# A change to a kernel

A Trainium2 kernel in raw Bass for eight cores. Each change is traced through the code before it is run; then its result is given, and at the end why.

## The inputs

From the reference program:

~~~python
kernel_name = 'mk_seq_postln_d1_jaxref_1024_0453b4'
def setup_inputs(seed: int = 0):
    np.random.seed(seed)
    _w = jnp.asarray
    def _L0_attn_setup():
        import jax, jax.numpy as jnp
        import numpy as np
        D_MODEL = 1024
        N_HEADS = 16
        D_LATENT = 256
        HEAD_DIM = D_MODEL // N_HEADS
        def apply_rope(x):
            B, T, H, D = x.shape
            inv_freq = 1.0 / 10000.0 ** (jnp.arange(0, D, 2, dtype=jnp.float32) / D)
            t = jnp.arange(T, dtype=jnp.float32)
            freqs = t[:, None] * inv_freq[None, :]
            sin_f = jnp.sin(freqs)[None, :, None, :]
            cos_f = jnp.cos(freqs)[None, :, None, :]
            x1, x2 = jnp.split(x, 2, axis=-1)
            return jnp.concatenate([x1 * cos_f - x2 * sin_f, x1 * sin_f + x2 * cos_f], axis=-1)
        key = jax.random.key(seed)
        ks = jax.random.split(key, 10)
        B, T = (4, 4096)
        s = lambda fan_in: 1.0 / np.sqrt(fan_in)
        return {'x': jax.random.normal(ks[0], (B, T, D_MODEL), dtype=jnp.float32), 'Wq': jax.random.normal(ks[1], (D_MODEL, D_MODEL), dtype=jnp.float32) * s(D_MODEL), 'bq': jnp.zeros((D_MODEL,), jnp.float32), 'Wdown': jax.random.normal(ks[2], (D_MODEL, D_LATENT), dtype=jnp.float32) * s(D_MODEL), 'bdown': jnp.zeros((D_LATENT,), jnp.float32), 'Wup': jax.random.normal(ks[3], (D_LATENT, 2 * D_MODEL), dtype=jnp.float32) * s(D_LATENT), 'bup': jnp.zeros((2 * D_MODEL,), jnp.float32), 'Wout': jax.random.normal(ks[4], (D_MODEL, D_MODEL), dtype=jnp.float32) * s(D_MODEL), 'bout': jnp.zeros((D_MODEL,), jnp.float32)}
    _L0_attn_in = _L0_attn_setup()
    def _L0_ffn_setup():
        import jax, jax.numpy as jnp
        import numpy as np
        DIM = 1024
        HIDDEN = 3072
        SCALE = 1.0 / 127.0
        def _dequant(w_int, dtype):
            return w_int.astype(dtype) * jnp.asarray(SCALE, dtype)
        key = jax.random.key(seed)
        k_x, k_g, k_u, k_d = jax.random.split(key, 4)
        x = jax.random.normal(k_x, (4, 2048, DIM), dtype=jnp.float32)
        w_gate = jax.random.randint(k_g, (HIDDEN, DIM), -127, 128, dtype=jnp.int32)
        w_up = jax.random.randint(k_u, (HIDDEN, DIM), -127, 128, dtype=jnp.int32)
        w_down = jax.random.randint(k_d, (DIM, HIDDEN), -127, 128, dtype=jnp.int32)
        return {'x': x, 'w_gate': w_gate, 'w_up': w_up, 'w_down': w_down}
    _L0_ffn_in = _L0_ffn_setup()
    _d = {
        "L0_attn_x": _L0_attn_in["x"],
        "L0_attn_Wq": _L0_attn_in["Wq"],
        "L0_attn_bq": _L0_attn_in["bq"],
        "L0_attn_Wdown": _L0_attn_in["Wdown"],
        "L0_attn_bdown": _L0_attn_in["bdown"],
        "L0_attn_Wup": _L0_attn_in["Wup"],
        "L0_attn_bup": _L0_attn_in["bup"],
        "L0_attn_Wout": _L0_attn_in["Wout"],
        "L0_attn_bout": _L0_attn_in["bout"],
        "L0_ffn_w_gate": _L0_ffn_in["w_gate"],
        "L0_ffn_w_up": _L0_ffn_in["w_up"],
        "L0_ffn_w_down": _L0_ffn_in["w_down"],
    }
    _x0 = _d["L0_attn_x"]
    _d["L0_attn_x"] = jax.random.normal(jax.random.fold_in(jax.random.key(seed), 1), (4, 8192, 1024), dtype=_x0.dtype)
    del _x0
    return _d
~~~

## The kernel

This version passes the check below. Parts that the changes do not touch are left out, as marked.

~~~python
# ... lines 1 to 4 stand in the diff
from concourse.bass_utils import run_bass_kernel_spmd
F32 = mybir.dt.float32
BF16 = mybir.dt.bfloat16
I32 = mybir.dt.int32
U16 = mybir.dt.uint16
AF = mybir.ActivationFunctionType
ALU = mybir.AluOpType
AX = mybir.AxisListType
NCORES = 8
D = 1024
NH = 16
HD = 64
DL = 256
FF = 3072
TPC = 4096
ST = 512
NST = TPC // ST
XC = D // 128
NCH = TPC // 128
MT = FF // 128
EPS = 1e-5
SCL_FF = 1.0 / (127.0 * 127.0)
EXP_SET = "natural_log_exp_and_others"
SILU_SET = "silu_and_others"
HPOS = ([16, 17, 18, 19] + [12, 13] + [20, 21, 22, 23] + [14, 15] + [8, 9, 10, 11] +
        [0, 1, 2, 3] + [4, 5, 6, 7])
HALVES = [
    ([("lat", 0, 0), ("lat", 1, 0)], [("q", 0, 0), ("v", 0, 0), ("v", 0, 1)]),
    ([("q", 1, 0), ("v", 1, 0), ("v", 1, 1)], [("q", 2, 0), ("q", 3, 0)]),
    ([("q", 4, 0), ("k", 0, 0), ("k", 1, 0)],
     [("v", 2, 0), ("q", 5, 0), ("k", 2, 0), ("v", 2, 1), ("k", 3, 0)]),
# ... lines 36 to 58 stand in the diff
    x_d = nc.dram_tensor("x", [TPC, D], F32, kind="ExternalInput")
    wq_d = nc.dram_tensor("wq", [128, 8192], F32, kind="ExternalInput")
    wdl_d = nc.dram_tensor("wdl", [128, 2048], F32, kind="ExternalInput")
    wupk_d = nc.dram_tensor("wupk", [128, 2048], F32, kind="ExternalInput")
    wupv_d = nc.dram_tensor("wupv", [128, 2048], F32, kind="ExternalInput")
    wout_d = nc.dram_tensor("wout", [128, 8192], F32, kind="ExternalInput")
    wg_d = nc.dram_tensor("wg", [128, 24576], I32, kind="ExternalInput")
    wu_d = nc.dram_tensor("wu", [128, 24576], I32, kind="ExternalInput")
    wdn_d = nc.dram_tensor("wdn", [128, 24576], I32, kind="ExternalInput")
    bias_d = nc.dram_tensor("bias", [128, 48], F32, kind="ExternalInput")
    bv_d = nc.dram_tensor("bv", [128, D], F32, kind="ExternalInput")
    bout_d = nc.dram_tensor("bout", [128, D], F32, kind="ExternalInput")
    id_d = nc.dram_tensor("idm", [128, 128], F32, kind="ExternalInput")
    y_d = nc.dram_tensor("y", [TPC, D], F32, kind="ExternalOutput")
    v_s = nc.dram_tensor("v_s", [NCH, 128, D], BF16)
    x1_s = nc.dram_tensor("x1_s", [TPC, D], BF16)
    x1t_s = nc.dram_tensor("x1t_s", [NST, 128, 4 * D], BF16)
    ctx = contextlib.ExitStack()
    E = ctx.enter_context
    with ctx:
# ... lines 79 to 84 left out
        wdl = sb("wdl", U0 + 16384, 2048, BF16)
        wupk = sb("wupk", U0 + 20480, 2048, BF16)
        wupv = sb("wupv", U0 + 24576, 2048, BF16)
        xT = [sb(f"xT{i}", U0 + 28672 + 8192 * i, 4096, BF16) for i in range(2)]
        lat = sb("lat", U0 + 45056, 1024, BF16)
# ... lines 90 to 103 left out
        V = [sb(f"V{i}", O0 + 12288 + 2048 * i, 1024, BF16) for i in range(2)]
        PT = [sb(f"PT{i}", O0 + 16384 + 4096 * i, 2048, BF16) for i in range(2)]
        avn = [sb(f"avn{i}", O0 + 24576 + 2048 * i, 1024, BF16) for i in range(2)]
        x1 = [sb(f"x1_{i}", O0 + 28672 + 2048 * i, 1024, BF16) for i in range(2)]
        x1t = [sb(f"x1t{i}", O0 + 32768 + 2048 * i, 1024, BF16) for i in range(2)]
        bout = sb("bout_sb", O0 + 36864, 1024, F32)
# ... lines 110 to 117 left out
        rc2 = sb("rc2", O0 + 47808, 32, F32)
        T0 = O0 + 51200
        st6 = [sb(f"st6_{i}", T0 + 64 * i, 12, F32) for i in range(2)]
        mv = [sb(f"mv{i}", T0 + 128 + 32 * i, 2, F32) for i in range(2)]
        rstd = [sb(f"rstd{i}", T0 + 192 + 32 * i, 1, F32) for i in range(2)]
        nmb = [sb(f"nmb{i}", T0 + 256 + 32 * i, 1, F32) for i in range(2)]
        vep = sb("vep", T0 + 320, 1, F32)
        bvt = sb("bvt", T0 + 384, 1024, F32)
        h = sb("h", O0, 12288, BF16)
        x1Tb1 = sb("x1Tb1", O0 + 24576, 4096, BF16)
        x1k = [sb(f"x1k{i}", O0 + 32768 + 2048 * i, 1024, BF16) for i in range(2)]
        r2 = [sb(f"r2_{i}", O0 + 36864 + 4096 * i, 1024, F32) for i in range(3)]
# ... lines 130 to 135 stand in the diff
        PR = [E(nc.psum_tensor(f"PR{i}", [128, 512], F32)) for i in range(3)]
        X = E(nc.psum_tensor("X", [128, 512], F32))
# ... lines 138 to 144 stand in the diff
        d_wg = sem("d_wg")
        d_wu = [sem(f"d_wu{k}") for k in range(8)]
# ... lines 147 to 153 stand in the diff
        p_pr, p_s, p_av, p_wo, p_t = (sem("p_pr"), sem("p_s"), sem("p_av"), sem("p_wo"),
                                      sem("p_t"))
        p_g, p_u, p_dn = sem("p_g"), sem("p_u"), sem("p_dn")
        a_pr, a_s, a_ex, a_av, a_t = (sem("a_pr"), sem("a_s"), sem("a_ex"), sem("a_av"),
                                      sem("a_t"))
        a_sil, a_y = sem("a_sil"), sem("a_y")
        v_z, v_odd = sem("v_z"), sem("v_odd")
        v_pr, v_cp, v_mx, v_sum, v_rc, v_pt = (
            sem("v_pr"), sem("v_cp"), sem("v_mx"), sem("v_sum"), sem("v_rc"), sem("v_pt"))
        v_wo, v_bn, v_mv = sem("v_wo"), sem("v_bn"), sem("v_mv")
        v_h, v_r2, v_bn2, v_mv2 = sem("v_h"), sem("v_r2"), sem("v_bn2"), sem("v_mv2")
        g_xb, g_sub, g_p, g_rs, g_st = (sem("g_xb"), sem("g_sub"), sem("g_p"), sem("g_rs"),
# ... lines 166 to 200 stand in the diff
                        pe.wait_ge(d_wq[a], 16)
                        x3 = x[:, :].rearrange("p (c k f t) -> p c f k t", c=8, k=4, f=2)
                        for e in range(2):
                            for c in range(8):
                                o = a * 1024 + c * 128 + e * 64
                                for hf in range(2):
                                    mm = pe.matmul(
                                        PR[n % 3][64 * hf:64 * hf + 64, 256 * e:256 * e + 256],
                                        wq[:, o:o + 64], x3[:, c, hf],
# ... lines 210 to 216 stand in the diff
                                o = a * 256 + c * 128 + e * 64
                                for hf in range(2):
                                    mm = pe.matmul(
                                        PR[n % 3][64 * hf:64 * hf + 64, 256 * e:256 * e + 256],
                                        wupk[:, o:o + 64], l3[:, c, hf],
# ... lines 222 to 237 stand in the diff
                    if c >= 3:
                        pe.wait_ge(a_av, c - 2)
                    if c >= 4:
                        pe.wait_ge(v_wo, 2 * (c - 3))
                    for g in range(8):
                        col = ck * 1024 + g * 128
                        for hf in range(2):
                            o = ((g // 4) * 2 + hf) * 512 + (g % 4) * 128
                            mm = pe.matmul(S[:, o:o + 128],
                                           Q[st % 2][64 * hf:64 * hf + 64, col:col + 128],
                                           K[st % 2][64 * hf:64 * hf + 64, col:col + 128],
                                           start=True, stop=True)
                    mm.then_inc(p_s, 1)
                def weigh_values(c):
                    pe.wait_ge(v_pt, 4 * (c + 1))
                    pe.wait_ge(d_v[c % 2], 16 * (c // 2 + 1))
# ... lines 254 to 258 left out
                    for g in range(8):
                        for hf in range(2):
                            b = ((g // 4) * 2 + hf) * 4 + g % 4
                            n = hf * 8 + g
                            mm = pe.matmul(S[64 * hf:64 * hf + 64, g * 128:(g + 1) * 128],
                                           V[c % 2][:, n * 64:(n + 1) * 64],
                                           PT[c % 2][:, b * 128:(b + 1) * 128],
                                           start=True, stop=True)
                    mm.then_inc(p_av, 1)
                def project_out(c):
# ... lines 269 to 275 left out
                    for hf in range(2):
                        for j in range(8):
                            mm = pe.matmul(S[:, 1024 + hf * 512:1536 + hf * 512],
# ... lines 279 to 281 left out
                        mm.then_inc(p_wo, 1)
                def turn(c):
# ... lines 284 to 286 left out
                    if c == 0:
                        pe.wait_ge(d_id, 16)
                    xo = X[:, :].bitcast(BF16)
                    for j in range(8):
                        mm = pe.transpose(xo[:, j * 128:(j + 1) * 128],
                                          x1[c % 2][:, j * 128:(j + 1) * 128], ident[:, :])
                    mm.then_inc(p_t, 1)
                def gate_up(n):
                    st, m = n // MT, n % MT
                    x = x1Tb[st % 2][:, :].rearrange("p (k j t) -> p k j t", k=4, j=8)
                    if m == 0:
# ... lines 298 to 305 stand in the diff
                        mm = pe.matmul(PR[2 * n % 3][:, :],
                                       wg[:, m * 1024 + j * 128:m * 1024 + (j + 1) * 128],
                                       x[:, :, j, :], start=(j == 0), stop=(j == 7))
                    mm.then_inc(p_g, 1)
                    if st == 0 and m % 3 == 0:
                        pe.wait_ge(d_wu[m // 3], 48)
                    if n >= 1:
                        pe.wait_ge(a_sil, n)
                    for j in range(8):
                        mm = pe.matmul(PR[(2 * n + 1) % 3][:, :],
                                       wu[:, m * 1024 + j * 128:m * 1024 + (j + 1) * 128],
                                       x[:, :, j, :], start=(j == 0), stop=(j == 7))
                    mm.then_inc(p_u, 1)
                KORD = list(range(9, MT)) + list(range(9))
                def down(n):
                    t, hf = n // 2 % 4, n % 2
                    if n == 0:
                        pe.wait_ge(a_av, NCH)
                        pe.wait_ge(v_wo, 2 * NCH)
                    if n >= 4:
                        pe.wait_ge(v_r2, n - 3)
                    for j, k in enumerate(KORD):
                        if n == 0 and k % 3 == 0:
                            pe.wait_ge(d_wdn[k // 3], 48)
                        if n % 8 == 0:
                            pe.wait_ge(v_h, MT * (n // 8) + max(KORD[:j + 1]) + 1)
                        o = HPOS[k] * 512 + t * 128
                        mm = pe.matmul(DB[n % 4], h[:, o:o + 128],
# ... lines 334 to 343 stand in the diff
                        weigh_values(i - 2)
                    if i >= 3:
                        project_out(i - 3)
                    for u in then:
                        project(*u)
                    if i >= 4:
                        turn(i - 4)
                weigh_values(NCH - 2)
                project_out(NCH - 3)
                gate_up(0)
                turn(NCH - 4)
# ... lines 355 to 364 left out
                for st in range(NST):
# ... lines 366 to 370 left out
            def _(act):
                def evict(n, st, kind, a, b):
                    src = PR[n % 3]
                    act.wait_ge(p_pr, n + 1)
                    if kind == "lat":
                        act.activation(lat[:, a * 512:(a + 1) * 512], src[:, :], AF.Identity,
                                       bias=bdl[:, a:a + 1]).then_inc(a_pr, 1)
                    else:
                        dst, bs = (Q, bq) if kind == "q" else (K, bk)
# ... lines 380 to 385 left out
                        op.then_inc(a_pr, 1)
# ... lines 387 to 400 left out
                def collect(c):
                    act.wait_ge(p_av, c + 1)
# ... lines 403 to 417 left out
                                   AF.Copy).then_inc(a_t, 1)
                def finish_tile(n):
                    act.wait_ge(g_st2, n + 1)
                    act.activation(r2[n % 3][:, :], r2[n % 3][:, :], AF.Identity,
                                   bias=nmb[n % 2][:, :], scale=rstd[n % 2][:, :]
                                   ).then_inc(a_y, 1)
                def silu(n):
                    act.wait_ge(p_g, n + 1)
                    if n >= 2:
                        act.wait_ge(v_h, n - 1)
                    act.activation(sil[n % 2][:, :], PR[2 * n % 3][:, :], AF.Silu,
# ... lines 429 to 440 stand in the diff
                    if i >= 5:
                        turned(i - 5)
# ... lines 443 to 449 stand in the diff
                collect(NCH - 2)
                silu(0)
                turned(NCH - 4)
                collect(NCH - 1)
                silu(1)
                turned(NCH - 3)
                silu(2)
                turned(NCH - 2)
                silu(3)
                silu(4)
                turned(NCH - 1)
                for st in range(NST):
                    for m in range(5 if st == 0 else 0, MT):
                        silu(MT * st + m)
                    for n in range(max(4 * st - 1, 0), 4 * st + 3):
                        finish_tile(n)
                finish_tile(4 * NST - 1)
            @blk.vector
            def _(ve):
                def evict(n, st, kind, a, b):
# ... lines 470 to 478 stand in the diff
                    dst, bs = (Q, bq) if kind == "q" else (K, bk)
                    o = dst[st % 2][:, :].rearrange("p (n g t) -> p g n t", g=16, t=2)
                    b2 = bs[:, 2 * a:2 * a + 2].unsqueeze(2).unsqueeze(3)
                    ve.tensor_tensor(o[:, 2 * a:2 * a + 2],
                                     PR[n % 3][:, :].rearrange("p (g n t) -> p g n t", g=2, t=2),
                                     b2.broadcast_to([128, 2, 128, 2]), ALU.add).then_inc(v_pr, 1)
                def pick_odd(c, b):
                    i_ = S[32 * b:32 * b + 32, :].rearrange("p (n b g t) -> p n b g t",
                                                            b=4, g=16, t=2)
                    o = Sc[c % 2][32 * b:32 * b + 32, :].rearrange("p (n g) -> p n g", g=16)
                    k = odd[32 * b:32 * b + 32, :].rearrange("p (n g) -> p n g", g=16)
# ... lines 490 to 506 left out
                def turn(c, b):
                    if b == 0:
                        ve.wait_ge(g_p, c + 1)
                        if c >= 2:
                            ve.wait_ge(p_av, c - 1)
# ... lines 512 to 529 left out
                        ve.wait_ge(v_wo, 2 * c + hf + 1)
                        ve.bn_stats(st6[0][:, 6 * hf:6 * hf + 6],
                                    x[:, hf * 512:(hf + 1) * 512]).then_inc(v_bn, 1)
                def scale_of(c):
                    ve.wait_ge(v_bn, 2 * (c + 1))
                    if c >= 2:
                        ve.wait_ge(g_st, c - 1)
                    ve.bn_aggr(mv[c % 2][:, :], st6[0][:, :].rearrange("p (a b) -> p a b", b=6)
                               ).then_inc(v_mv, 1)
                ve.memset(PT[0][:, :], 0.0).then_inc(v_z, 1)
                ve.memset(PT[1][:, :], 0.0).then_inc(v_z, 1)
                ve.wait_ge(d_c, 16)
# ... lines 542 to 551 stand in the diff
                        pick_odd(i, 0)
                    if i >= 1:
                        inverse(i - 1)
                    if i >= 0:
                        for b in range(1, 4):
                            pick_odd(i, b)
                    for u in early[:1]:
                        evict(*u)
                    if i >= 0:
                        largest(i)
                    for u in early[1:]:
                        evict(*u)
# ... lines 564 to 574 left out
                    if i % 4 == 1:
# ... lines 576 to 578 left out
                        for u in late:
                            evict(*u)
                    else:
                        for u in late[:1]:
# ... lines 583 to 585 left out
                        for u in late[1:2]:
# ... lines 587 to 589 left out
                        for u in late[2:]:
                            evict(*u)
                def hidden(n):
# ... lines 593 to 595 left out
                    if n == 0:
                        ve.wait_ge(p_av, NCH - 1)
                    elif n == 6:
                        ve.wait_ge(p_av, NCH)
                    elif n == 12:
                        ve.wait_ge(g_x1, NCH - 2)
                    elif n == 16:
                        ve.wait_ge(g_x1, NCH - 1)
                    elif n == 20:
# ... lines 605 to 608 left out
                    ve.tensor_tensor(h[:, o:o + 512], PR[(2 * n + 1) % 3][:, :], sil[n % 2][:, :],
# ... lines 610 to 619 left out
                for hf in range(2):
                    residual(NCH - 2, hf)
                spread(NCH - 2)
                scale_of(NCH - 2)
                hidden(1)
                for hf in range(2):
                    residual(NCH - 1, hf)
                spread(NCH - 1)
                scale_of(NCH - 1)
                for st in range(NST):
                    for m in range(2 if st == 0 else 0, MT):
                        hidden(MT * st + m)
# ... lines 632 to 638 stand in the diff
                        ve.wait_ge(d_x1k[n % 2], 16 * (n // 2 + 1))
                        if n >= 3:
                            ve.wait_ge(d_y[n % 3], 16 * (n // 3))
                        for hf in range(2):
                            ve.wait_ge(p_dn, 2 * n + hf + 1)
                            ve.scalar_tensor_tensor(
                                r[:, hf * 512:(hf + 1) * 512], DB[(2 * n + hf) % 4], SCL_FF,
                                x1k[n % 2][:, hf * 512:(hf + 1) * 512], ALU.mult,
                                ALU.add).then_inc(v_r2, 1)
                            ve.wait_ge(v_r2, 2 * n + hf + 1)
                            if n >= 1 and hf == 0:
                                ve.wait_ge(v_mv2, n)
                            ve.bn_stats(st6[1][:, 6 * hf:6 * hf + 6],
                                        r[:, hf * 512:(hf + 1) * 512]).then_inc(v_bn2, 1)
                        ve.wait_ge(v_bn2, 2 * (n + 1))
                        if n >= 2:
                            ve.wait_ge(g_st2, n - 1)
                        ve.bn_aggr(mv[n % 2][:, :], st6[1][:, :].rearrange("p (a b) -> p a b", b=6)
                                   ).then_inc(v_mv2, 1)
# ... lines 658 to 672 stand in the diff
                            sp.wait_ge(g_x1, c - 2)
                        sp.dma_start(xk[c % 3][:, :], x_d[c * 128:(c + 1) * 128, :]
                                     ).then_inc(d_xk[c % 3], 16)
                    if 0 <= i - 4 < NCH:
                        c = i - 4
                        sp.wait_ge(g_x1, c + 1)
                        sp.dma_start(x1_s[c * 128:(c + 1) * 128, :], x1[c % 2][:, :]
                                     ).then_inc(d_x1[c % 2], 16)
                    if 0 <= i - 5 < NCH:
                        c = i - 5
# ... lines 683 to 699 stand in the diff
                        sp.dma_start(x1Tb0[:, :], x1t_s[0, :, :]).then_inc(d_x1T[0], 16)
                def residual_in(n):
                    if n >= 2:
                        sp.wait_ge(v_r2, 2 * (n - 1))
                    sp.dma_start(x1k[n % 2][:, :], x1_s[n * 128:(n + 1) * 128, :]
                                 ).then_inc(d_x1k[n % 2], 16)
                def tile_out(n):
                    sp.wait_ge(a_y, n + 1)
                    sp.dma_start(y_d[n * 128:(n + 1) * 128, :], r2[n % 3][:, :]
                                 ).then_inc(d_y[n % 3], 16)
                for b in range(2):
                    sp.wait_ge(d_x1[b], 16 * (NCH // 2))
                    sp.wait_ge(d_x1t[b], 16 * (NCH // 2))
                sp.wait_ge(p_t, NCH)
                for st in range(NST):
                    if st + 1 < NST:
                        if st:
                            sp.wait_ge(p_u, MT * st)
                        sp.dma_start(x1Tb[(st + 1) % 2][:, :], x1t_s[st + 1, :, :]
                                     ).then_inc(d_x1T[(st + 1) % 2], 16)
                    residual_in(4 * st)
                    residual_in(4 * st + 1)
                    if st:
                        tile_out(4 * st - 1)
                    for t in range(3):
                        if t < 2:
                            residual_in(4 * st + t + 2)
                        tile_out(4 * st + t)
                tile_out(4 * NST - 1)
                for b in range(3):
                    sp.wait_ge(d_y[b], 16 * ((4 * NST - b + 2) // 3))
            @blk.gpsimd
# ... lines 732 to 758 stand in the diff
                gp.wait_ge(d_bo, 16)
                def add_bias(c):
                    gp.wait_ge(d_xk[c % 3], 16 * (c // 3 + 1))
                    gp.tensor_tensor(xk[c % 3][:, :], xk[c % 3][:, :], bout[:, :],
                                     ALU.add).then_inc(g_xb, 1)
                def probs(c):
                    e4 = Eb[:, :].rearrange("p (n g) -> p n g", g=16).unsqueeze(3)
                    r4 = rc2[:, :].rearrange("p (n e) -> p n e", e=2).unsqueeze(2)
                    gp.wait_ge(v_rc, c + 1)
                    gp.tensor_tensor(rc2[:, :].rearrange("p (n e) -> p n e", e=2),
                                     rc[:, :].unsqueeze(2).broadcast_to([128, 16, 2]),
                                     par.unsqueeze(1).broadcast_to([128, 16, 2]),
# ... lines 771 to 784 left out
                                     ALU.subtract).then_inc(g_sub, 1)
                def scale_of(c):
                    m = mv[c % 2]
                    gp.wait_ge(v_mv, c + 1)
                    if c >= 2:
                        gp.wait_ge(g_x1, c - 1)
                    gp.tensor_tensor(vep[:, :], m[:, 1:2], eps, ALU.add).then_inc(g_ve, 1)
                    gp.wait_ge(g_ve, c + 1)
                    gp.tensor_tensor(rstd[c % 2][:, :], vep[:, :], mhalf, ALU.pow).then_inc(g_rs, 1)
                    gp.wait_ge(g_rs, c + 1)
                    gp.tensor_scalar(nmb[c % 2][:, :], m[:, 0:1], rstd[c % 2][:, :], -1.0, ALU.mult,
# ... lines 796 to 801 stand in the diff
                    gp.tensor_scalar(x1[c % 2][:, :], xk[c % 3][:, :], rstd[c % 2][:, :],
                                     nmb[c % 2][:, :], ALU.mult, ALU.add).then_inc(g_x1, 1)
                for i in range(NCH):
                    if i % 4 == 0 and i // 4 + 2 < NST:
                        load_x(i // 4 + 2)
                    if i >= 1:
                        probs(i - 1)
                    if i >= 4:
                        scale_of(i - 4)
                        normalise(i - 4)
                    subtract(i)
                    if i >= 2:
                        add_bias(i - 2)
                    if 2 <= i < 26:
                        m = i - 2
# ... lines 817 to 824 stand in the diff
                scale_of(NCH - 4)
                normalise(NCH - 4)
                add_bias(NCH - 2)
                load_up(4)
                add_bias(NCH - 1)
                load_up(5)
                scale_of(NCH - 3)
                normalise(NCH - 3)
                for k in range(6, 8):
                    load_up(k)
                gp.wait_ge(p_s, NCH)
# ... lines 836 to 850 left out
                for n in range(4 * NST):
# ... lines 852 to 871 left out
def kernel(L0_attn_x, L0_attn_Wq, L0_attn_bq, L0_attn_Wdown, L0_attn_bdown,
# ... lines 873 to 899 left out
    common = dict(
        wq=_lhsT_pieces(Wq), wdl=_lhsT_pieces(Wd), wupk=_lhsT_pieces(Wuk),
        wupv=_rows(Wuv), wout=_rows(Wo),
# ... lines 903 to 906 left out
        bout=np.ascontiguousarray(np.broadcast_to(bo, (128, D))),
# ... lines 908 to 910 left out
    for i in range(NCORES):
# ... lines 912 to 914 left out
        m["xt"] = np.ascontiguousarray(
            xc.reshape(NST, ST, XC, 128).transpose(0, 3, 2, 1).reshape(NST, 128, XC * ST))
        in_maps.append(m)
    nc = build_nc()
    res = run_bass_kernel_spmd(nc, in_maps, core_ids=list(range(NCORES)))
# ... lines 920 to 923 left out
~~~

## The check

Each version is built for the chip and then run in the instruction-level simulator with its race detector on. The run must end, and the outputs must be finite and agree with the reference within bounds. A version can fail by a data race, a semaphore race, a deadlock, NaN or inf, wrong values, a read of memory that it has not written, or a refusal by the build. The simulator fills memory that was never written with NaN and refuses most reads of bytes that still belong to an earlier tile.

## Change 1, to the kernel above

~~~diff
--- before.py
+++ after.py
@@ -1,4 +1,5 @@
 import contextlib
+import itertools
 import numpy as np
 import concourse.bass as bass
 import concourse.mybir as mybir
@@ -36,23 +37,48 @@
     ([("q", 6, 0), ("k", 4, 0), ("k", 5, 0)],
      [("k", 6, 0), ("q", 7, 0), ("k", 7, 0), ("v", 3, 0), ("v", 3, 1)]),
 ]
-QTR = [first + then for first, then in HALVES]
-USES = [u for quarter in QTR for u in quarter]
-NU = len(USES)
-QBASE = [sum(len(x) for x in QTR[:k]) for k in range(4)]
-def on_act(kind, a):
-    return kind == "lat" or (kind == "q" and a != 3) or (kind == "k" and a not in (3, 6))
-def on_dve(kind, a):
-    return not on_act(kind, a)
-ABEF = [sum(on_act(u[0], u[1]) for u in USES[:n]) for n in range(NU + 1)]
-VBEF = [sum(on_dve(u[0], u[1]) for u in USES[:n]) for n in range(NU + 1)]
-def a_through(n):
-    return (n // NU) * ABEF[NU] + ABEF[n % NU + 1]
-def v_through(n):
-    return (n // NU) * VBEF[NU] + VBEF[n % NU + 1]
-LAST_Q = max(n for n, u in enumerate(USES) if u[0] in "qk")
+HEADS = ([("lat", 0, 0), ("lat", 1, 0)] + [("k", a, 0) for a in range(8)] +
+         [("q", a, 0) for a in range(8)])
+VALUES = [("v", a, b) for a in range(4) for b in range(2)]
+def slots():
+    plan, n = {}, 0
+    for i in range(-1, NCH):
+        st = i // 4 + 1
+        first, then = [], []
+        if i == -1:
+            first = [(0,) + u for u in HEADS]
+        elif i == 0:
+            first = [(0,) + u for u in VALUES] + [(1,) + u for u in HALVES[0][0]]
+            then = [(1, "q", 0, 0)]
+        elif i == 1:
+            first = [(1, "q", 1, 0)] + [(1, "v", a, b) for a in range(2) for b in range(2)]
+            then = [(1,) + u for u in HALVES[1][1]]
+        elif st < NST:
+            first = [(st,) + u for u in HALVES[i % 4][0]]
+            then = [(st,) + u for u in HALVES[i % 4][1]]
+        k = len(first)
+        numbered = [(n + j,) + u for j, u in enumerate(first + then)]
+        plan[i] = numbered[:k], numbered[k:]
+        n += len(numbered)
+    return plan
+PLAN = slots()
+USES = [u for i in range(-1, NCH) for u in PLAN[i][0] + PLAN[i][1]]
+NUSE = len(USES)
+def on_act(st, kind, a):
+    if kind == "lat":
+        return True
+    if st == 0:
+        return kind != "v" and a % 2 == 0
+    return (kind == "q" and a != 3) or (kind == "k" and a not in (3, 6))
+def on_dve(st, kind, a):
+    return not on_act(st, kind, a)
+ATHRU = list(itertools.accumulate(int(on_act(*u[1:4])) for u in USES))
+VTHRU = list(itertools.accumulate(int(on_dve(*u[1:4])) for u in USES))
+XLAST = [max(u[0] for u in USES if u[1] == st and u[2] in ("lat", "q")) for st in range(NST)]
+LATENT = [max(u[0] for u in USES if u[1] == st and u[2] == "lat") for st in range(NST)]
+QKLAST = [max(u[0] for u in USES if u[1] == st and u[2] in ("q", "k")) for st in range(NST)]
 def use_no(st, kind, a, b=0):
-    return st * NU + USES.index((kind, a, b))
+    return next(u[0] for u in USES if u[1:] == (st, kind, a, b))
 def build_nc():
     nc = bass.Bass("TRN2", target_bir_lowering=False)
     xt_d = nc.dram_tensor("xt", [NST, 128, XC * ST], F32, kind="ExternalInput")
@@ -130,6 +156,8 @@
         sil = [sb(f"sil{i}", O0 + 49152 + 1024 * i, 512, BF16) for i in range(2)]
         x1Tb = [x1Tb0, x1Tb1]
         vtok = [vtok0, vtok1]
+        def values_of(c):
+            return x1[c - 2] if c in (2, 3) else vtok[c % 2]
         bq, bk, bdl = bias[:, 0:16], bias[:, 16:32], bias[:, 32:34]
         par, eps, mhalf = bias[:, 34:36], bias[:, 36:37], bias[:, 37:38]
         S = E(nc.psum_tensor("S", [128, 2048], F32))
@@ -138,7 +166,8 @@
         DB = [S[:, 512 * k:512 * (k + 1)] for k in range(4)]
         def sem(name):
             return E(nc.semaphore(name))
-        d_c, d_xT, d_wdl = sem("d_c"), [sem("d_xT0"), sem("d_xT1")], sem("d_wdl")
+        d_c, d_xT = sem("d_c"), [sem("d_xT0"), sem("d_xT1")]
+        d_wdl = [sem(f"d_wdl{k}") for k in range(2)]
         d_wq = [sem(f"d_wq{m}") for m in range(8)]
         d_wk, d_wv, d_wo, d_bv, d_bo, d_id = (sem("d_wk"), sem("d_wv"), sem("d_wo"), sem("d_bv"),
                                               sem("d_bo"), sem("d_id"))
@@ -147,7 +176,8 @@
         d_wdn = [sem(f"d_wdn{k}") for k in range(8)]
         d_xp = [sem(f"d_xp{k}") for k in range(4)]
         d_xk = [sem(f"d_xk{i}") for i in range(3)]
-        d_vs, d_v = [sem("d_vs0"), sem("d_vs1")], [sem("d_v0"), sem("d_v1")]
+        d_vs = [sem(f"d_vs{k}") for k in range(4)]
+        d_v = [sem("d_v0"), sem("d_v1")]
         d_x1, d_x1t = [sem("d_x10"), sem("d_x11")], [sem("d_x1t0"), sem("d_x1t1")]
         d_x1T, d_x1k = [sem("d_x1T0"), sem("d_x1T1")], [sem("d_x1k0"), sem("d_x1k1")]
         d_y = [sem(f"d_y{i}") for i in range(3)]
@@ -166,35 +196,21 @@
                                         sem("g_st"))
         g_x1, g_r2 = sem("g_x1"), sem("g_r2")
         g_ve, g_ve2, g_rs2, g_st2 = sem("g_ve"), sem("g_ve2"), sem("g_rs2"), sem("g_st2")
-        def quarter_of(i):
-            st = i // 4 + 1
-            if st >= NST:
-                return st, 0, []
-            return st, st * NU + QBASE[i % 4], QTR[i % 4]
-        def halves_of(i):
-            st, n0, uses = quarter_of(i)
-            numbered = [(n0 + j, st) + u for j, u in enumerate(uses)]
-            k = len(HALVES[i % 4][0])
-            return numbered[:k], numbered[k:]
         with nc.Block() as blk:
             @blk.tensor
             def _(pe):
                 def project(n, st, kind, a, b):
                     out = PR[n % 3][:, :]
                     if n >= 3:
-                        if a_through(n - 3):
-                            pe.wait_ge(a_pr, a_through(n - 3))
-                        if v_through(n - 3):
-                            pe.wait_ge(v_pr, v_through(n - 3))
+                        if ATHRU[n - 3]:
+                            pe.wait_ge(a_pr, ATHRU[n - 3])
+                        if VTHRU[n - 3]:
+                            pe.wait_ge(v_pr, VTHRU[n - 3])
                     x = xT[st % 2]
                     if kind == "lat":
                         if a == 0:
-                            if st:
-                                pe.wait_ge(d_xT[st % 2], 16 * ((st + 1) // 2))
-                            pe.wait_ge(d_wdl, 16)
+                            pe.wait_ge(d_xT[st % 2], 16 * ((st + 1) // 2))
                         for c in range(8):
-                            if st == 0 and a == 0 and c % 2 == 0:
-                                pe.wait_ge(d_xp[c // 2], 16)
                             mm = pe.matmul(out, wdl[:, a * 1024 + c * 128:a * 1024 + (c + 1) * 128],
                                            x[:, c * 512:(c + 1) * 512], start=(c == 0), stop=(c == 7))
                     elif kind == "q":
@@ -210,7 +226,7 @@
                                         start=(c == 0), stop=(c == 7))
                     elif kind == "k":
                         pe.wait_ge(d_wk, 16)
-                        pe.wait_ge(a_pr, a_through(use_no(st, "lat", 1)))
+                        pe.wait_ge(a_pr, ATHRU[LATENT[st]])
                         l3 = lat[:, :].rearrange("p (c k f t) -> p c f k t", c=2, k=4, f=2)
                         for e in range(2):
                             for c in range(2):
@@ -222,16 +238,29 @@
                                         start=(c == 0), stop=(c == 1))
                     else:
                         pe.wait_ge(d_wv, 16)
-                        pe.wait_ge(a_pr, a_through(use_no(st, "lat", 1)))
+                        pe.wait_ge(a_pr, ATHRU[LATENT[st]])
                         for c in range(2):
                             mm = pe.matmul(out, lat[:, c * 512 + a * 128:c * 512 + (a + 1) * 128],
                                            wupv[:, c * 1024 + b * 512:c * 1024 + (b + 1) * 512],
                                            start=(c == 0), stop=(c == 1))
                     mm.then_inc(p_pr, 1)
+                def first_latent():
+                    for c in range(8):
+                        if c % 2 == 0:
+                            pe.wait_ge(d_xp[c // 2], 16)
+                        for a in range(2):
+                            if c == 0:
+                                pe.wait_ge(d_wdl[a], 16)
+                            mm = pe.matmul(PR[a][:, :],
+                                           wdl[:, a * 1024 + c * 128:a * 1024 + (c + 1) * 128],
+                                           xT[0][:, c * 512:(c + 1) * 512],
+                                           start=(c == 0), stop=(c == 7))
+                            if c == 7:
+                                mm.then_inc(p_pr, 1)
                 def scores(c):
                     st, ck = c // 4, c % 4
-                    pe.wait_ge(a_pr, a_through(NU * st + LAST_Q))
-                    pe.wait_ge(v_pr, v_through(NU * st + LAST_Q))
+                    pe.wait_ge(a_pr, ATHRU[QKLAST[st]])
+                    pe.wait_ge(v_pr, VTHRU[QKLAST[st]])
                     if c >= 1:
                         pe.wait_ge(a_s, 4 * c)
                         pe.wait_ge(v_cp, 4 * c)
@@ -298,8 +327,8 @@
                         pe.wait_ge(d_x1T[st % 2], 16 * (st // 2 + 1))
                     if n == 0:
                         pe.wait_ge(d_wg, 16 * MT)
-                        pe.wait_ge(a_pr, a_through(NU * NST - 1))
-                        pe.wait_ge(v_pr, v_through(NU * NST - 1))
+                        pe.wait_ge(a_pr, ATHRU[NUSE - 1])
+                        pe.wait_ge(v_pr, VTHRU[NUSE - 1])
                     if n >= 2:
                         pe.wait_ge(v_h, n - 1)
                     for j in range(8):
@@ -334,10 +363,13 @@
                                        wdn[:, k * 1024 + hf * 512:k * 1024 + (hf + 1) * 512],
                                        start=(j == 0), stop=(j == MT - 1))
                     mm.then_inc(p_dn, 1)
-                for i in range(-4, NCH):
+                for i in range(-1, NCH):
                     if i >= 0:
                         scores(i)
-                    first, then = halves_of(i)
+                    first, then = PLAN[i]
+                    if i < 0:
+                        first_latent()
+                        first = first[2:]
                     for u in first:
                         project(*u)
                     if i >= 2:
@@ -429,12 +461,12 @@
                                    scale=1.0 / 127.0).then_inc(a_sil, 1)
                 act.preload_act_table_set(EXP_SET)
                 act.wait_ge(d_c, 16)
-                for i in range(-4, NCH):
-                    first, then = halves_of(i)
+                for i in range(-1, NCH):
+                    first, then = PLAN[i]
                     if i >= 0:
                         pick_even(i)
                     for u in first:
-                        if on_act(u[2], u[3]):
+                        if on_act(*u[1:4]):
                             evict(*u)
                     if i >= 2:
                         collect(i - 2)
@@ -443,7 +475,7 @@
                     if i >= 0:
                         exps(i)
                     for u in then:
-                        if on_act(u[2], u[3]):
+                        if on_act(*u[1:4]):
                             evict(*u)
                 act.preload_act_table_set(SILU_SET)
                 turned(NCH - 5)
@@ -470,9 +502,9 @@
                     ve.wait_ge(p_pr, n + 1)
                     if kind == "v":
                         c = 4 * st + a
-                        if c >= 2 and b == 0:
-                            ve.wait_ge(d_vs[c % 2], 128 * (c // 2))
-                        ve.tensor_tensor(vtok[c % 2][:, b * 512:(b + 1) * 512], PR[n % 3][:, :],
+                        if c >= 4 and b == 0:
+                            ve.wait_ge(d_vs[(c - 2) % 4], 128 * ((c - 2) // 4 + 1))
+                        ve.tensor_tensor(values_of(c)[:, b * 512:(b + 1) * 512], PR[n % 3][:, :],
                                          bvt[:, b * 512:(b + 1) * 512], ALU.add
                                          ).then_inc(v_pr, 1)
                         return
@@ -542,10 +574,10 @@
                 ve.tensor_copy(odd[:, :], par[:, 1:2].broadcast_to([128, 256])).then_inc(v_odd, 1)
                 ve.wait_ge(d_bv, 16)
                 ve.wait_ge(v_odd, 1)
-                for i in range(-4, NCH):
-                    first, then = halves_of(i)
-                    early = [u for u in first if on_dve(u[2], u[3])]
-                    late = [u for u in then if on_dve(u[2], u[3])]
+                for i in range(-1, NCH):
+                    first, then = PLAN[i]
+                    early = [u for u in first if on_dve(*u[1:4])]
+                    late = [u for u in then if on_dve(*u[1:4])]
                     if i >= 1:
                         total(i - 1)
                     if i >= 0:
@@ -632,7 +664,7 @@
                     if st == 0:
                         ve.wait_ge(g_xb, NCH)
                         ve.wait_ge(a_ex, NCH)
-                        ve.wait_ge(d_vs[1], 128 * (NCH // 2))
+                        ve.wait_ge(d_vs[3], 128 * (NCH // 4))
                     for t in range(4):
                         n = 4 * st + t
                         r = r2[n % 3]
@@ -658,15 +690,29 @@
             @blk.sync
             def _(sp):
                 sp.dma_start(bias[:, :], bias_d[:, :]).then_inc(d_c, 16)
+                def values_out(i):
+                    for n, st, kind, a, b in (PLAN[i][0] + PLAN[i][1] if i < NCH else []):
+                        if kind == "v" and b == 1:
+                            c = 4 * st + a
+                            sp.wait_ge(v_pr, VTHRU[n])
+                            rows = v_s[c, :, :].rearrange("(b g t) (n d) -> b t n g d",
+                                                          b=4, t=2, d=64)
+                            for b in range(4):
+                                for t in range(2):
+                                    sp.dma_start(rows[b, t], values_of(c)[2 * b + t:128:8, :].rearrange(
+                                        "p (g d) -> p g d", d=64)).then_inc(d_vs[c % 4], 16)
+                def values_in(c):
+                    sp.wait_ge(d_vs[c % 4], 128 * (c // 4 + 1))
+                    if c >= 2:
+                        sp.wait_ge(p_av, c - 1)
+                    sp.dma_start(V[c % 2][:, :], v_s[c, :, :]).then_inc(d_v[c % 2], 16)
+                sp.wait_ge(d_xp[3], 16)
                 sp.dma_start(bvt[:, :], bv_d[:, :]).then_inc(d_bv, 16)
-                for i in range(-4, NCH + 5):
-                    if i == 0:
-                        sp.dma_start(bout[:, :], bout_d[:, :]).then_inc(d_bo, 16)
-                    if 0 <= i < NCH:
-                        sp.wait_ge(d_vs[i % 2], 128 * (i // 2 + 1))
-                        if i >= 2:
-                            sp.wait_ge(p_av, i - 1)
-                        sp.dma_start(V[i % 2][:, :], v_s[i, :, :]).then_inc(d_v[i % 2], 16)
+                sp.dma_start(bout[:, :], bout_d[:, :]).then_inc(d_bo, 16)
+                values_out(0)
+                for i in range(NCH + 5):
+                    if i < NCH:
+                        values_in(i)
                     if 0 <= i - 1 < NCH:
                         c = i - 1
                         if c >= 3:
@@ -683,17 +729,8 @@
                         sp.wait_ge(a_t, c + 1)
                         sp.dma_start(x1t_s[c // 4, :, (c % 4) * 1024:(c % 4 + 1) * 1024],
                                      x1t[c % 2][:, :]).then_inc(d_x1t[c % 2], 16)
-                    st, n0, uses = quarter_of(i)
-                    for j, (kind, a, b) in enumerate(uses):
-                        if kind == "v" and b == 1:
-                            c = 4 * st + a
-                            sp.wait_ge(v_pr, v_through(n0 + j))
-                            rows = v_s[c, :, :].rearrange("(b g t) (n d) -> b t n g d",
-                                                          b=4, t=2, d=64)
-                            for b in range(4):
-                                for t in range(2):
-                                    sp.dma_start(rows[b, t], vtok[c % 2][2 * b + t:128:8, :].rearrange(
-                                        "p (g d) -> p g d", d=64)).then_inc(d_vs[c % 2], 16)
+                    if i:
+                        values_out(i)
                     if i == 12:
                         for b in range(2):
                             sp.wait_ge(d_x1t[b], 32)
@@ -732,27 +769,26 @@
             def _(gp):
                 def load_x(st):
                     if st >= 2:
-                        gp.wait_ge(p_pr, NU * (st - 1))
+                        gp.wait_ge(p_pr, XLAST[st - 2] + 1)
                     gp.dma_start(xT[st % 2][:, :], xt_d[st, :, :]).then_inc(d_xT[st % 2], 16)
                 def load_up(k):
                     for m in range(3 * k, 3 * k + 3):
                         gp.dma_start(wu[:, m * 1024:(m + 1) * 1024],
                                      wu_d[:, m * 1024:(m + 1) * 1024]).then_inc(d_wu[k], 16)
-                gp.dma_start(wdl[:, :], wdl_d[:, :]).then_inc(d_wdl, 16)
-                for k in range(4):
+                gp.dma_start(wdl[:, 0:1024], wdl_d[:, 0:1024]).then_inc(d_wdl[0], 16)
+                gp.dma_start(xT[0][:, 0:1024], xt_d[0, :, 0:1024]).then_inc(d_xp[0], 16)
+                gp.dma_start(wdl[:, 1024:2048], wdl_d[:, 1024:2048]).then_inc(d_wdl[1], 16)
+                for k in range(1, 4):
                     gp.dma_start(xT[0][:, k * 1024:(k + 1) * 1024],
                                  xt_d[0, :, k * 1024:(k + 1) * 1024]).then_inc(d_xp[k], 16)
+                gp.dma_start(wupk[:, :], wupk_d[:, :]).then_inc(d_wk, 16)
                 for m in range(8):
                     gp.dma_start(wq[:, m * 1024:(m + 1) * 1024], wq_d[:, m * 1024:(m + 1) * 1024]
                                  ).then_inc(d_wq[m], 16)
-                    if m == 1:
-                        gp.dma_start(wupk[:, :], wupk_d[:, :]).then_inc(d_wk, 16)
-                    if m == 3:
-                        gp.dma_start(wupv[:, :], wupv_d[:, :]).then_inc(d_wv, 16)
+                gp.dma_start(wupv[:, :], wupv_d[:, :]).then_inc(d_wv, 16)
+                load_x(1)
                 gp.dma_start(ident[:, :], id_d[:, :]).then_inc(d_id, 16)
-                gp.wait_ge(p_pr, QBASE[2])
-                load_x(1)
-                gp.wait_ge(d_vs[1], 256)
+                gp.wait_ge(d_vs[1], 128)
                 for k in range(2):
                     gp.dma_start(wout[:, k * 4096:(k + 1) * 4096],
                                  wout_d[:, k * 4096:(k + 1) * 4096]).then_inc(d_wo, 16)
@@ -796,6 +832,8 @@
                                      ALU.mult).then_inc(g_st, 1)
                 def normalise(c):
                     gp.wait_ge(g_st, c + 1)
+                    if c < 2:
+                        gp.wait_ge(d_vs[c + 2], 128)
                     if c >= 2:
                         gp.wait_ge(p_t, c - 1)
                         gp.wait_ge(d_x1[c % 2], 16 * (c // 2))
@@ -817,8 +855,8 @@
                         gp.dma_start(wg[:, m * 1024:(m + 1) * 1024],
                                      wg_d[:, m * 1024:(m + 1) * 1024]).then_inc(d_wg, 16)
                     if i == NCH - 4:
-                        gp.wait_ge(p_pr, NU * NST)
-                        gp.wait_ge(d_vs[0], 128 * (NCH // 2))
+                        gp.wait_ge(p_pr, NUSE)
+                        gp.wait_ge(d_vs[2], 128 * (NCH // 4))
                     if i >= NCH - 4:
                         load_up(i - NCH + 4)
                 probs(NCH - 1)
~~~

### Trace

1. Hunks in order.
- `import itertools`.
- `PLAN` replaces `QTR`; new `ATHRU`, `VTHRU`, `XLAST`, `LATENT`, `QKLAST`.
- `values_of`: chunks 2, 3 go to `x1[0]`, `x1[1]`.
- `d_wdl` becomes two semaphores; `d_vs` four.
- `project`: new counts; the `d_xp` and `d_wdl` waits are removed; `first_latent` is added (PR[0], PR[1]).
- `scores`, `gate_up`: new counts. The PE, ACT and DVE loops start at -1.
- DVE `evict`: new `d_vs` wait; final wait `d_vs[3]`.
- SP: `values_out`, `values_in`; `bvt` load behind `d_xp[3]`; `bout` load moved.
- GpSimd: load order, `load_x` wait, `d_vs[1]` 128, `normalise` wait, `d_vs[2]`.

2. Numbering. Slot -1: n=0,1 lat, 2–9 k, 10–17 q. Slot 0: n=18–25 v of st 0, 26–27 lat of st 1, then 28 = q0. Slot 1: 29 = q1, 30–33 = v(1,0,·), v(1,1,·), then 34, 35 = q2, q3. Slot 2: 36–38, then 39–43. Slot 3: 44–46, then 47–51. Each super-tile keeps 26 uses (2+8+8+8), so `NUSE` = 208, equal to the old `NU * NST`. All st 1 uses appear once.

3. Weights for lat. Is `wdl` read unloaded once the wait leaves `project`? `first_latent` has `pe.wait_ge(d_wdl[a], 16)` at c == 0 for both halves, and `d_xp[c // 2]` before columns c·512; piece k covers 1024 columns, that is c = 2k, 2k+1. PE runs these before any `project`. The two groups are interleaved but lie in PR[0] and PR[1], separate 512-column fp32 tensors, each with its own `start`. The increments at c == 7 come a=0 then a=1, so `p_pr` 1 and 2 match n=0, 1. The Trainium skill, "TensorE: Matmul & The Clock Gate", states that matmuls finish in program order. The q uses of st 0 read `xT[0]` after all four `d_xp` waits. For st 1, `d_xT[1]` ≥ 16; st 2, `d_xT[0]` ≥ 16; st 7, `d_xT[1]` ≥ 64 (loads 1, 3, 5, 7). These counts agree.

4. `xT` reuse. `load_x(2)` at GpSimd i=0 waits `p_pr` ≥ `XLAST[0] + 1` = 18, covering q7 at n=17, the last reader of `xT[0]`. `load_x(3)` at i=4 waits for n=48 (q7 of st 1), value 49. Only lat and q read `xT`, so the weaker wait suffices.

5. `lat` reuse. ACT evict of n=26 waits `p_pr` ≥ 27, so the v matmuls 18–25 that read `lat` are complete. For st 2, lat is n=52, after the last k and v of st 1 (n=51). Readers wait `ATHRU[LATENT[st]]`. Nothing is open here.

6. Q and K. st 1 writes Q[1] at n=28, not Q[0]. `scores(0)` waits both counts through `QKLAST[0]` = 17. Odd heads of st 0 now go to DVE, whose printed path handles any `a`; the ACT q/k lines are left out. `early` in slot -1 is evicted by `early[:1]` and `early[1:]`; `late` is empty. Slot 0 has one `then` use, on ACT. Slot 1 has `late` = [q3], taken by the `i % 4 == 1` branch.

7. `d_vs` counts. Each chunk stores 8 DMAs, 128 on `d_vs[c % 4]`. Evict of c=4 into `vtok[0]` waits `d_vs[2]` ≥ 128, the store of chunk 2 out of `x1[0]`. The last reader of `vtok[0]` is the store of chunk 0, which counts on `d_vs[0]`. For c=5 the wait is `d_vs[3]` ≥ 128, chunk 3, while `vtok[1]` was read by chunk 1's store on `d_vs[1]`. For c=6 the wait is `d_vs[0]` ≥ 256, chunk 4, the true previous user; c=31 waits `d_vs[1]` ≥ 1024, chunk 29, also right. So c=4 and c=5 wait on the wrong store. Does another chain order them?

8. Chains for c=4 (n=30, slot 1 `early[1:]`, or `early[:1]` since q1 is on ACT). The Trainium skill, "DMA: Bandwidth & Descriptors", states that HWDGE completion is not FIFO per issuing engine. Each of these stores has 16 partitions (`2 * b + t:128:8`), so k = 16 if the DRAM side's slowest dim n (16) divides too: `(n d)` with d=64 gives n=16. The same page states that each engine's semaphore write is strongly ordered after all earlier writes from that engine. On the chip, chunk 2's full count would thus imply chunk 0's writes, and hence its reads, have finished. That is an implicit ring order, not a wait on chunk 0's semaphore; whether the race detector credits it, the Trainium skill does not say. An explicit chain is sought next.

9. Who waits on `d_vs[0]` ≥ 128? SP in `values_in(0)`, after `values_out(0)` has issued all four chunks. Chunk 2's DMAs are issued before that wait, so `d_vs[2]` carries no knowledge of it. After it SP issues the V[0] load (`d_v[0]`), first awaited by `weigh_values(0)` at PE i=2, later than n=30. In DVE slot 1 before the evict: `total(0)`, `pick_odd(1, ·)`, `inverse(0)`, `p_pr` ≥ 31. PE before n=30 has waited on `a_pr`, `v_pr`, `a_s`, `v_cp`, weights, `d_xp`, `d_xT[1]`; `load_x(1)` is issued before GpSimd's `d_vs[1]` wait. No path reaches `d_vs[0]`.

10. For c=5 (n=32): GpSimd waits `d_vs[1]` ≥ 128 before its loop, then `subtract(0)` increments `g_sub`, which feeds `exps(0)` and `total(0)` on DVE; those waits are in lines left out, but the data flow makes the chain likely. That covers chunk 1's store, so c=5 probably closes. It covers `d_vs[1]` only; chunk 0's store on `d_vs[0]` is tied to it solely by ring order again. The write of `vtok[0][:, 0:512]` at n=30 has no semaphore path from the eight DMAs that read `vtok[0]`.

11. Deadlock check. SP `values_out(0)` waits for n=19..25; DVE needs `d_bv`, issued after `d_xp[3]`, which GpSimd issues unconditionally. In DVE slot 0, `largest(0)` sits between evicts 18 and 19 and needs only picks. ACT slot 0 evicts 26, 27 before `exps(0)`; `exps(0)` needs `subtract(0)`, which needs `d_vs[1]` (n=21 evicted) and `d_bo`. Evicts 19–25 need no exps. PE n=28 waits for n=25 only. SP i=1 `values_out(1)` waits n=31, 33, whose evicts wait on chunks 2, 3, already issued. No cycle forms.

12. `x1` borrow. `normalise(0)`, `(1)` wait `d_vs[c + 2]` ≥ 128 before overwriting. `x1` is 1024 BF16 per partition, the width written. `d_vs[2]` reaches 256 only after chunk 6, whose evict follows the wait of c=4. Final waits: `d_vs[2]` 1024 is chunk 30, `d_vs[3]` 1024 is chunk 31, as before.

13. Weighing. Counts, banks and progress hold. The open item is the DVE write of chunk 4 into `vtok[0]` under `d_vs[(c - 2) % 4]`, which names chunk 2's store from `x1[0]` rather than chunk 0's store from `vtok[0]`. The gap exists on every schedule, though values would likely survive through ring order. The forecast is a data race on `vtok[0]` at n=30; a pass needs the detector to credit same-queue DMA order.

Verdict before the run: it fails with a data race (chance of passing: 30 in 100).

### Result

The version passed the check.

## Why change 1 passed

A near version failed with a data race:

~~~text
RaceCondition: Single-core race (core 0)
READ(lat_50) without proper synchronization with prior op WRITE(lat_50) which is Activation instruction #24, but this READ is only synchronized with Activation instructions through #23.
Prior Instruction I-11265 : ACT Activation out=[dt.bfloat16@lat_50_set+512:[[1024, 128], [1, 512]]] in=[dt.float32@PR2_set:[[512, 128], [1, 512]], dt.float32@bias_sb_60_set+33:[[48, 128], [1, 1]], 1, 0] func=ActivationFunctionType.Identity  update:S[a_pr]++1
[cut]
~~~

From that version to this one (the hunks that bear on the fault; 4 others are left out):

~~~diff
--- before.py
+++ after.py
@@ -49,6 +49,6 @@
             first = [(0,) + u for u in HEADS]
         elif i == 0:
-            first = [(0,) + u for u in VALUES[:4]] + [(1,) + u for u in HALVES[0][0]]
-            then = [(1, "q", 0, 0)] + [(0,) + u for u in VALUES[4:]]
+            first = [(0,) + u for u in VALUES] + [(1,) + u for u in HALVES[0][0]]
+            then = [(1, "q", 0, 0)]
         elif i == 1:
             first = [(1, "q", 1, 0)] + [(1, "v", a, b) for a in range(2) for b in range(2)]
@@ -157,4 +157,6 @@
         x1Tb = [x1Tb0, x1Tb1]
         vtok = [vtok0, vtok1]
+        def values_of(c):
+            return x1[c - 2] if c in (2, 3) else vtok[c % 2]
         bq, bk, bdl = bias[:, 0:16], bias[:, 16:32], bias[:, 32:34]
         par, eps, mhalf = bias[:, 34:36], bias[:, 36:37], bias[:, 37:38]
@@ -500,7 +503,7 @@
                     if kind == "v":
                         c = 4 * st + a
-                        if c >= 2 and b == 0:
-                            ve.wait_ge(d_vs[c % 2], 128 * (c // 2))
-                        ve.tensor_tensor(vtok[c % 2][:, b * 512:(b + 1) * 512], PR[n % 3][:, :],
+                        if c >= 4 and b == 0:
+                            ve.wait_ge(d_vs[(c - 2) % 4], 128 * ((c - 2) // 4 + 1))
+                        ve.tensor_tensor(values_of(c)[:, b * 512:(b + 1) * 512], PR[n % 3][:, :],
                                          bvt[:, b * 512:(b + 1) * 512], ALU.add
                                          ).then_inc(v_pr, 1)
@@ -697,8 +700,8 @@
                             for b in range(4):
                                 for t in range(2):
-                                    sp.dma_start(rows[b, t], vtok[c % 2][2 * b + t:128:8, :].rearrange(
-                                        "p (g d) -> p g d", d=64)).then_inc(d_vs[c % 2], 16)
+                                    sp.dma_start(rows[b, t], values_of(c)[2 * b + t:128:8, :].rearrange(
+                                        "p (g d) -> p g d", d=64)).then_inc(d_vs[c % 4], 16)
                 def values_in(c):
-                    sp.wait_ge(d_vs[c % 2], 128 * (c // 2 + 1))
+                    sp.wait_ge(d_vs[c % 4], 128 * (c // 4 + 1))
                     if c >= 2:
                         sp.wait_ge(p_av, c - 1)
~~~

The near version's fault was the reuse of `lat`. It placed `VALUES[4:]` of super-tile 0 after the lat uses of super-tile 1, so lat took n=22, 23 and those v matmuls n=25 to 28. The message's writer fits n=23: `PR2` (23 % 3 = 2), `lat_50_set+512`, bias column 33. The reader is likely n=25. It waits `ATHRU[LATENT[st]]` for st 0 and `ATHRU[n - 3]`, which reaches n=22 only.

The line `first = [(0,) + u for u in VALUES] + [(1,) + u for u in HALVES[0][0]]` makes the v uses n=18 to 25. The ACT evict of n=26 waits `act.wait_ge(p_pr, n + 1)`, 27, so every reader has finished. This rule comes from the code.

The other tight place is `vtok[0]` at chunk 4. Its wait, `d_vs[(c - 2) % 4]`, names chunk 2's stores, not chunk 0's. `values_out` issues chunk 0's eight DMAs first, on the same SP queue and with the same shapes. The Trainium skill, "DMA: Bandwidth & Descriptors", states that such DMAs take the lowest-numbered k engines, and that when a later descriptor of one engine's queue completes, earlier ones have finished reading. A count of 128 on `d_vs[2]` thus follows chunk 0's reads. The detector likely credits this order; no message says so. On the chip: not run.

The trace in hindsight. Step 8 derived the order that protects `vtok[0]`, then set it aside as "an implicit ring order, not a wait on chunk 0's semaphore". Step 13 turned that into "The gap exists on every schedule" and forecast a race. Steps 8 and 13 left open whether the detector credits that order, and the verdict leaned, with no source, to the view that only a wait on `d_vs[0]` counts, so it rested on unknown detector behaviour.

The printed code showed both chunks leaving through one `sp.dma_start(rows[b, t], ...)` line in `values_out(0)`, chunk 0 first, with equal shapes and a wait for the full 128. The hazard is a write after a DMA's read, the case that the page cited in step 8 orders. Its statement that completion is not FIFO concerns DMAs on different numbers of engines. The missing explicit wait does stand in the passing version, so steps 7 and 9 are correct as facts. Step 5 closed the `lat` risk correctly, and the counts of steps 2, 4 and 7 recount as written.

To carry over. When a buffer is overwritten under a wait on another DMA's semaphore, check whether that DMA was issued later on the same queue, with the same shape, and is awaited at its full count, before calling the old reads unordered. When uses of a single-slot buffer such as `lat` are reordered, number them and check that every reader of the old contents comes before the next writer.
